# A change to a kernel

A Trainium2 kernel in raw Bass. Each change is traced through the code before it is run; then its result is given, and at the end why.

## The inputs

From the reference program:

~~~python
kernel_name = 'mk_gps_d1_gnn_r16_95bb1b'
~~~

The reference program's inputs, by name, type and shape:

~~~text
x: float32 [3125, 256]
src: int32 [100000]
dst: int32 [100000]
edge_attr_16: float32 [100000, 16]
L0_gnn_W_l: float32 [256, 256]
L0_gnn_b_l: float32 [256]
L0_gnn_W_r: float32 [256, 256]
L0_gnn_b_r: float32 [256]
L0_gnn_W_e: float32 [256, 16]
L0_gnn_att: float32 [4, 64]
L0_gnn_bias: float32 [256]
L0_mix_Wq: float32 [4, 256, 256]
L0_mix_Wk: float32 [4, 256, 256]
L0_mix_Wv: float32 [4, 256, 256]
L0_mix_Wo: float32 [4, 256, 256]
L0_mix_bo: float32 [4, 256]
L0_mix_ln1_g: float32 [4, 256]
L0_mix_ln1_b: float32 [4, 256]
L0_mix_W1: float32 [4, 256, 1024]
L0_mix_b1: float32 [4, 1024]
L0_mix_W2: float32 [4, 1024, 256]
L0_mix_b2: float32 [4, 256]
L0_mix_ln2_g: float32 [4, 256]
L0_mix_ln2_b: float32 [4, 256]
L0_ffn_Wr: float32 [256, 8]
L0_ffn_W1s: float32 [256, 1024]
L0_ffn_b1s: float32 [1024]
L0_ffn_W2s: float32 [1024, 256]
L0_ffn_b2s: float32 [256]
L0_ffn_W1p: float32 [8, 256, 1024]
L0_ffn_b1p: float32 [8, 1024]
L0_ffn_W2p: float32 [8, 1024, 256]
L0_ffn_b2p: float32 [8, 256]
~~~

## The kernel

This version passes the check below. Parts that the changes do not touch are left out, as marked.

~~~python
from contextlib import ExitStack
import numpy as np
import concourse.bass as bass
from concourse import mybir
F32 = mybir.dt.float32
I32 = mybir.dt.int32
U32 = mybir.dt.uint32
ALU = mybir.AluOpType
ACT = mybir.ActivationFunctionType
AX = mybir.AxisListType
N, D = 3125, 256
P = 125
# ... lines 13 to 22 left out
TE = 128
# ... lines 24 to 27 left out
GH = 4
HD = D // GH
GW = HD + 2
GD = GH * GW
IG = 4
BSTEPS = 7
# ... lines 34 to 39 left out
RING = 2 * BSTEPS
ROUNDS = STEPS // RING
CH = -(-IG * STEPS // 128)
ITEMS = 128 * CH
RI = IG * RING
STAGED = RI * (ROUNDS + 2)
ZSLOTS = NT * D // (IG * GD)
EARLY = 4
LTS = BSTEPS
EA0 = GD
MW = EA0 + ED + 1
WEIGH, SUM, ADD = 10, 11, 12
# ... lines 52 to 110 left out
def row(x, g, j):
    return x[:, g * GT + j, :] if isinstance(g, int) else x[:, bass.ds(g * GT + j, 1), :].rearrange("p a d -> p (a d)")
def picked(a, l):
    if isinstance(l, int):
        return a[l]
    return a[bass.ds(l, 1)].rearrange("a b c -> (a b) c" if len(a.shape) == 3 else "a b -> (a b)")
def mixer(nc, s, XS, KK, ident, w, x, xn_d, sums_d, xx_d, ln1, scale0):
    with ExitStack() as c:
        def sb(name, shape, dt=F32):
            return c.enter_context(nc.sbuf_tensor(name, shape, dt))
        def ps(name, shape):
            return c.enter_context(nc.psum_tensor(name, shape, F32))
# ... lines 123 to 212 left out
        def _(p):
# ... lines 214 to 217 left out
            def group(a, g):
                return a[:, g * GT:(g + 1) * GT, :] if isinstance(g, int) else a[:, bass.ds(g * GT, GT), :]
            def parts_of(g):
                rows = slice(g * GN, (g + 1) * GN) if isinstance(g, int) else bass.ds(g * GN, GN)
# ... lines 222 to 273 left out
        def _(pe):
            def cols(g, j):
                return slice((g * GT + j) * P, (g * GT + j + 1) * P) if isinstance(g, int) else bass.ds((g * GT + j) * P, P)
# ... lines 277 to 417 left out
        def _(a):
            for t in range(2 * GT, 4 * GT):
                a.activation(KK[:, t, :], XS[:, t, :], ACT.Copy, scale=scale0[:, t:t + 1]).then_inc(s["m_first_out"], 1)
            with a.Fori(0, DEPTH) as l:
                def rows_out(n, g, tiles):
                    for j in tiles:
                        u = NT * n + g * GT + j
                        a.wait_ge(s["m_kq_full"], TILES * l + u + 1)
                        a.activation(queries(g)[:, j, :] if n else row(KE, g, j), pH[0:P, ROWS_OF(u), 0:D], ACT.Copy).then_inc(s["m_kq_act"], 1)
# ... lines 427 to 466 left out
        def _(v):
# ... lines 468 to 479 left out
            def group_cols(g):
                return lambda k: HT[:, k, g * GN:(g + 1) * GN] if isinstance(g, int) else HT[:, k, bass.ds(g * GN, GN)]
# ... lines 482 to 512 left out
            def add_rows(l, g, base, parity, which, n):
                x = XS[:, g * GT:(g + 1) * GT, :] if isinstance(g, int) else XS[:, bass.ds(g * GT, GT), :]
# ... lines 515 to 676 left out
def graph_attention(nc, s, zone, XS, ident, x, xn_d, g, sums_d, scratch, ln1, ln1_of, scale0):
    key_d, dl_d, eat_d, ea_d, xl_d, wl_d, tl_d, breaks_d, any_d = (scratch[n] for n in ("key", "dl", "eat", "ea", "xl", "wl", "tl", "breaks", "any"))
    by_head = lambda a: a.rearrange("p (h d) -> p h d", h=GH)
    with ExitStack() as keep:
        def kept(name, shape, dt=F32):
            return keep.enter_context(nc.sbuf_tensor(name, shape, dt))
        XRW = kept("g_xr", [128, NW, GD])
# ... lines 684 to 686 left out
        attx = kept("g_attx", [128, GD])
        we = kept("g_we", [ED, GD])
        bias = kept("g_bias", [WN, D])
        with ExitStack() as c:
            XL = c.enter_context(nc.sbuf_tensor("p_xl", [WN, NW, GD], F32))
            XT = c.enter_context(nc.sbuf_tensor("p_xt", [128, KC, NW * WN], F32))
            wlr = c.enter_context(nc.sbuf_tensor("p_wlr", [128, KC, 2, GD], F32))
            blr = c.enter_context(nc.sbuf_tensor("p_blr", [WN, 2, GD], F32))
# ... lines 695 to 703 left out
            def sb(name, shape, dt=F32):
                return c.enter_context(nc.sbuf_tensor(name, shape, dt))
# ... lines 706 to 747 left out
            def _(sp):
# ... lines 749 to 783 left out
                sp.dma_start(XRW[WN:128, :, :], we[:, :].unsqueeze(1).broadcast_to([ED, NW, GD])).then_inc(s["p_we"], 16)
# ... lines 785 to 796 left out
            def _(a):
# ... lines 798 to 803 left out
                a.dma_start(blr[:, :, :], g["b_lr"].unsqueeze(0).broadcast_to([WN, 2, GD])).then_inc(s["p_b_lr"], 16)
                a.dma_start(bias[:, :], g["bias"].unsqueeze(0).broadcast_to([WN, D])).then_inc(s["p_attx"], 16)
                a.dma_start(attx[:, :], g["att_wide"].unsqueeze(0).broadcast_to([128, GD])).then_inc(s["p_attx"], 16)
                for q in range(NG):
                    a.wait_ge(s["p_t_full"], q + 1)
                    for k in range(KC):
                        ins = a.activation(XT[:, k, q * GN:(q + 1) * GN].rearrange("p (j n) -> p j n", j=GT), pT[:, GT * k:GT * k + GT, 0:P], ACT.Copy)
# ... lines 811 to 814 left out
                    for w in range(READY[q], READY[q + 1]):
                        a.wait_ge(s["p_lr"], w + 1)
                        a.activation(XL[:, w, :], pP[0:WN, w % 4, 0:GD], ACT.Copy).then_inc(s["p_xl"], 1)
# ... lines 818 to 821 left out
                for n in range(CH):
                    a.wait_ge(s["i_x"], CH + n + 1)
                    a.activation(DLX[:, n * 128:(n + 1) * 128], pX[(CH + n) % 2], ACT.Copy).then_inc(s["i_dl_out"], 1)
# ... lines 825 to 827 left out
            def _(p):
# ... lines 829 to 874 left out
                for n in range(IG * EARLY):
                    p.indirect_dma_start(out=zone[:, n * GD:(n + 1) * GD], out_offset=None, in_=xl_d,
                                         in_offset=bass.IndirectOffsetOnAxis(ap=SRCX[:, n:n + 1], axis=0)).then_inc(s["g_early"], 16)
                p.wait_ge(s["g_early"], 16 * IG * EARLY)
            @block.tensor
            def _(pe):
                def window(n, w):
                    for k in range(KC):
                        ins = pe.matmul(pP[0:WN, w % 4, 0:GD], XT[:, k, w * WN:(w + 1) * WN], wlr[:, k, n, :], start=(k == 0), stop=(k == KC - 1))
# ... lines 884 to 939 left out
            def _(v):
# ... lines 941 to 1065 left out
                for w in range(NW):
                    v.wait_ge(s["p_lr"], NW + w + 1)
                    v.tensor_tensor(XRW[0:WN, w, :], pP[0:WN, w % 4, 0:GD], blr[:, 1, :], ALU.add).then_inc(s["p_xr"], 1)
# ... lines 1069 to 1071 left out
        with ExitStack() as mid:
            ACC = mid.enter_context(nc.sbuf_tensor("g_acc", [WN, NW, MW], F32))
            with ExitStack() as c:
                def sb(name, shape, dt=F32):
                    return c.enter_context(nc.sbuf_tensor(name, shape, dt))
                ring = sb("a_g", [TE, RING - ZSLOTS, IG, GD])
# ... lines 1078 to 1080 left out
                R = sb("a_r", [TE, IG, GD])
# ... lines 1082 to 1099 left out
                pS = c.enter_context(nc.psum_tensor("a_pS", [128, IG, 512], F32))
# ... lines 1101 to 1107 left out
                def gathered(k):
                    if k < ZSLOTS:
                        return zone[:, k * IG * GD:(k + 1) * IG * GD].rearrange("p (i d) -> p i d", i=IG)
                    return ring[:, k - ZSLOTS, :, :]
                def rounds(eng, slot):
                    for t in range(RING):
                        slot(0, 0, t)
                    with nc.Fori(1, ROUNDS, engines=[eng.engine], head_slot={eng.engine: 0}) as i:
                        base = eng.snap(RING * i)
                        for t in range(RING):
# ... lines 1118 to 1121 left out
                def wait(eng, name, base, c):
                    if not isinstance(base, int) or base + c > 0:
                        eng.wait_ge(s[name], base + c)
                def exists(base, t, k):
                    return not isinstance(base, int) or 0 <= base + t + k < STEPS
                def at_start(i):
                    return isinstance(i, int) and i == 0
                def rows_landed(i, t):
                    return 64 * i if t < EARLY else 64 * i + 64
                def chain_of(i, t):
                    tau = t % BSTEPS
                    if not isinstance(i, int):
# ... lines 1134 to 1136 left out
                def four(base, c):
                    at = IG * (base + c)
                    return slice(at, at + IG) if isinstance(at, int) else bass.ds(at, IG)
                @block.sync
                def _(sp):
                    def sources(i, par, batch):
                        at = batch * BI
                        at = slice(at, at + BI) if isinstance(at, int) else bass.ds(at, BI)
# ... lines 1145 to 1150 left out
                    def breaks_of(batch, par):
                        at = batch * BI
                        at = slice(at, at + BI) if isinstance(at, int) else bass.ds(at, BI)
# ... lines 1154 to 1166 left out
                    def staged(i):
                        at = RI * i + 2 * RI
                        return slice(at, at + RI) if isinstance(at, int) else bass.ds(at, RI)
                    def slot(i, base, t):
                        if exists(base, t, 0) and t == TILES_AT:
                            wait(sp, "s_gathered", 32 * i, 0)
                            sp.dma_start(TIX[:, :], tl_d[staged(i)].unsqueeze(1)).then_inc(s["s_tiles"], 16)
                        elif exists(base, t, 0) and t == STORE_AT:
# ... lines 1175 to 1177 left out
                        elif exists(base, t, 0) and t == RING - attributes_ahead:
                            wait(sp, "s_staged", 32 * i, 0)
                        if exists(base, t, 0):
                            if t % BSTEPS == 0:
                                wait(sp, "a_scored1", base, t)
                                sources(i, 1 - t // BSTEPS, 2 * i + t // BSTEPS + 1)
                            wait(sp, "a_onehot", base, t + 1)
                            nodes_of(base, t + 2, t % 2)
                            wait(sp, "a_scored1", base, t - 2)
# ... lines 1187 to 1189 left out
                        if exists(base, t, -WEIGH):
                            wait(sp, "b_summed1", base, t - WEIGH - 1)
# ... lines 1192 to 1201 left out
                def _(p):
                    p.iota(node[:, :], pattern=[[0, 1]], base=0, channel_multiplier=1, allow_small_or_imprecise_dtypes=True).then_inc(s["a_const"], 1)
                    p.iota(nodes[:, :], pattern=[[1, WN]], base=0, channel_multiplier=0, allow_small_or_imprecise_dtypes=True).then_inc(s["a_const"], 1)
                    def slot(i, base, t):
                        if t == GATHER_AT:
                            p.wait_ge(s["s_tiles"], 16 * i + 16)
                            wait(p, "s_staged", 32 * i, 0)
# ... lines 1209 to 1215 left out
                        if at_start(i) and t < EARLY:
                            return
                        wait(p, "b_weighed", base, t + 1 - RING)
                        p.sem_inc(s["a_seen"], 1)
                        for j in range(IG):
                            n = IG * (t % BSTEPS) + j
                            if j % 2 == 0:
                                wait(p, f"a_scored{j // 2}", base, t + 1 - AHEAD)
                                p.sem_inc(s["a_seen"], 1)
                            p.indirect_dma_start(out=gathered(t)[:, j, :], out_offset=None, in_=xl_d,
                                                 in_offset=bass.IndirectOffsetOnAxis(ap=IX[:, t // BSTEPS, n:n + 1], axis=0)).then_inc(s[f"a_g{t}"], 16)
                    rounds(p, slot)
                @block.tensor
                def _(pe):
                    def slot(i, base, t):
                        scoring, summing = exists(base, t, 0), exists(base, t, -SUM)
# ... lines 1232 to 1234 left out
                        def window_rows(h, ws):
                            return XRW[:, bass.ds(ws[h], 1), :].rearrange("p a d -> p (a d)")
                        def scores_of_first(ws):
                            wait(pe, "a_gated0", base, t)
                            for j in (0, 1):
                                o = pS[0:TE, j, 0:GD]
                                pe.matmul(o, lt[:, j, :], window_rows(0, ws), start=True, stop=False)
                                ins = pe.matmul(o, ident[:, :], gathered(t)[:, j, :], start=False, stop=True)
                            ins.then_inc(s["a_scored0"], 1)
                        def scores_of_second(ws):
                            wait(pe, "a_filled", base, t + 1)
                            for j in (2, 3):
                                ins = pe.matmul(pS[0:TE, j, 0:GD], lt[:, j, :], window_rows(1, ws), start=False, stop=True, skip_group_check=True)
                            ins.then_inc(s["a_scored1"], 1)
                        def sums(h):
                            b = (t - SUM) % 2
                            wait(pe, f"b_added{h}", base, t - SUM)
                            for j in (2 * h, 2 * h + 1):
                                ins = pe.matmul(pM[0:WN, h, 0:MW], OH[:, b, j, :], M[:, b, j, :], start=(j == 2 * h), stop=(j == 2 * h + 1))
                            ins.then_inc(s[f"b_summed{h}"], 1)
                        if scoring:
                            both = pe.value_load(WP[0:1, (slice(base + t, base + t + 1) if isinstance(base, int) else bass.ds(base + t, 1))],
                                                 min_val=0, max_val=1023)
                            ws = [pe.snap(both & 31).with_bounds(min_val=0, max_val=NW - 1), pe.snap(both >> 5).with_bounds(min_val=0, max_val=NW - 1)]
                            wait(pe, "a_onehot", base, t + 1)
                            pe.wait_ge(s[f"a_eat{t % LTS}"], 32 * i + 16 * (t // LTS) + 16)
                            if not (at_start(i) and t < EARLY):
                                pe.wait_ge(s[f"a_g{t}"], rows_landed(i, t))
                            scores_of_first(ws)
                        if tau == 0:
                            wait(pe, "a_alpha", base, t)
                            pe.transpose(pA[0:CP, 0:TE], AX_[:, par, :, :].rearrange("p h i -> p (h i)"), ident[:, :]).then_inc(s["c_turned"], 1)
                        elif tau == 3:
                            pe.wait_ge(s["c_p"], n)
                            pe.wait_ge(s["c_cl"], n)
                            for d in range(2):
                                ins = pe.transpose(pY[0:TE, 256 + d * CP:256 + (d + 1) * CP], PC[:, d, :], ident[0:CP, 0:CP])
                            ins.then_inc(s["c_back"], 1)
                        if scoring:
                            scores_of_second(ws)
                        if tau == 1:
                            pe.wait_ge(s["c_rowscan"], n)
                            for d in range(2):
                                ins = pe.matmul(pY[0:CP, 240 + d:241 + d], ST[0:1, par, d, d:d + CP], one[:, :], start=True, stop=True)
                            ins.then_inc(s["c_cols"], 1)
                        if summing:
                            ts = (t - SUM) % RING
                            wait(pe, "b_weighed", base, t - SUM + 1)
                            if i is ROUNDS and t - 1 < WEIGH:
                                pe.wait_ge(s["b_shared"], t)
                            wait(pe, "b_onehot", base, t - SUM + 1)
                            pe.wait_ge(s[f"b_ea{(t - SUM) % 2}"], 112 * (i if t >= SUM else i - 1) + 16 * (ts // 2) + 16)
                            sums(0)
                        if tau == 0:
                            pe.wait_ge(s["c_scan"], n)
                            wait(pe, "c_pcx", n, -1)
                            rows = [by_item(pY[0:1, d * CP:(d + 1) * CP]) for d in range(2)]
                            eye = by_item(ident[0:CP, 0:CP])[:, :, 0:BI]
                            pe.matmul(rows[0][:, :, 1:], FB[:, 0, TE - 1:TE], eye, start=True, stop=True)
                            pe.matmul(rows[0][:, :, 0], one[:, :], by_item(ST[0:1, 1 - par, 0, 0:CP])[:, :, BI], start=True, stop=True)
                            pe.matmul(rows[1][:, :, BI], one[:, :], low[:, :], start=True, stop=True)
                            pe.matmul(rows[1][:, :, 0:BI], FB[:, 1, 0:1], eye, start=True, stop=True).then_inc(s["c_rows"], 1)
                        if summing:
                            sums(1)
                        if tau == 2:
                            pe.wait_ge(s["c_diff"], n)
                            pe.matmul(pA[0:1, 0:GH], FB[:, 0, 0:1], by_item(ident[0:CP, 0:CP])[:, :, 0], start=True, stop=True).then_inc(s["c_new"], 1)
                        elif tau == 4:
                            pe.wait_ge(s["c_fade"], n)
                            row = OH[0:1, (t - SUM) % 2, 0, :]
                            pe.matmul(pA[0:WN, 0:GH], row, fade[:, :], start=True, stop=False)
                            pe.matmul(pA[0:WN, 0:GH], row, minus[:, :], start=False, stop=True).then_inc(s["c_scale"], 1)
                    for j in (2, 3):
                        ins = pe.matmul(pS[0:TE, j, 0:GD], ident[:, :], XRW[:, 0, :], start=True, stop=True)
                    ins.then_inc(s["a_opened"], 1)
                    pe.wait_ge(s["a_const"], 7)
                    rounds(pe, slot)
                    tail(slot)
                @block.scalar
                def _(a):
# ... lines 1315 to 1325 stand in the diff
                                         pY[0:TE, 256:256 + 2 * CP].rearrange("p (d h i) -> p d h i", d=2, h=GH)[:, :, :, 0:BI], ACT.Copy).then_inc(s["c_pcx"], 1)
                            a.wait_ge(s["c_pcx"], n)
                        elif tau == 4:
                            a.wait_ge(s["c_less"], n)
                            a.activation(fade[:, :], fade[:, :], ACT.Exp).then_inc(s["c_fade"], 1)
                        if exists(base, t, -WEIGH):
                            ts = (t - WEIGH) % RING
                            of, m = PCX[:, ts // BSTEPS, :, :, :], M[:, t % 2, :, :]
                            first = IG * (ts % BSTEPS)
                            wait(a, "b_summed1", base, t - WEIGH - 1)
                            a.activation(m[:, :, 0:GD].rearrange("p i (h d) -> p i h d", h=GH)[:, :, :, HD:GW], of[:, first:first + IG, :, :], ACT.Copy)
                            for j in range(IG if exists(base, t, 0) else IG // 2):
                                for h in range(GH):
                                    part = slice(h * GW, h * GW + HD)
                                    ins = a.activation(m[:, j, part], gathered(ts)[:, j, part], ACT.Copy, scale=of[:, first + j, h, 0:1])
                            ins.then_inc(s["b_weighed"], 1)
# ... lines 1342 to 1348 stand in the diff
                def _(v):
                    v.memset(M[:, :, :, MW - 1:MW], 1.0).then_inc(s["a_const"], 1)
                    v.memset(ST[:, :, :, :], LOW)
                    v.memset(AX_[:, :, :, :], 0.0)
                    v.memset(BR[:, :, :, :], 0.0)
                    v.memset(ANY[:, :, :, :, :], LOW).then_inc(s["a_const"], 1)
                    v.memset(one[:, :], 1.0).then_inc(s["a_const"], 1)
                    v.memset(low[:, :], LOW).then_inc(s["a_const"], 1)
                    v.memset(minus[:, :], -1.0).then_inc(s["a_const"], 1)
                    v.wait_ge(s["a_const"], 7)
                    flat = ACC[:, :, :].rearrange("p w m -> p (w m)")
                    CLEARED = (2, 3, 4, 5, 6, 9, 10)
                    CLEAR_W = NW // len(CLEARED)
                    def onehot(i, t):
# ... lines 1363 to 1368 stand in the diff
                        par = 1 if odd else 0
                        scores = pA[0:CP, 0:TE]
                        def gate(h):
                            wait(v, f"a_scored{h}", base, t + 1)
                            v.scalar_tensor_tensor(out=R[:, 2 * h:2 * h + 2, :], in0=pS[0:TE, 2 * h:2 * h + 2, 0:GD], scalar=0.0,
                                                   in1=attx[:, :].unsqueeze(1).broadcast_to([TE, 2, GD]), op0=ALU.max, op1=ALU.mult).then_inc(s[f"a_gated{h}"], 1)
                        def add(h, at):
                            wait(v, f"b_summed{h}", base, t - ADD + 1)
                            wait(v, f"b_added{1 - h}", base, t - ADD + h)
                            w = flat[:, bass.ds(at[h].with_bounds(min_val=0, max_val=(NW - 1) * MW), MW)]
                            v.tensor_tensor(w, w, pM[0:WN, h, 0:MW], ALU.add).then_inc(s[f"b_added{h}"], 1)
                        if adding:
                            q = base + (t - ADD)
                            both = v.value_load(WP[0:1, (slice(q, q + 1) if isinstance(q, int) else bass.ds(q, 1))], min_val=0, max_val=1023)
                            at = [v.snap((both & 31) * MW), v.snap((both >> 5) * MW)]
                        if tau == 5:
                            v.wait_ge(s["c_scale"], n)
                            wait(v, "b_added1", base, t - ADD)
                            w = flat[:, bass.ds(at[0].with_bounds(min_val=0, max_val=(NW - 1) * MW), GD)].rearrange("p (h d) -> p h d", h=GH)[:, :, 0:HD + 1]
                            v.scalar_tensor_tensor(out=w, in0=pA[0:WN, 0:GH].unsqueeze(2).broadcast_to([WN, GH, HD + 1]), scalar=1.0,
                                                   in1=w, op0=ALU.add, op1=ALU.mult).then_inc(s["c_faded"], 1)
                            if not scoring:
                                v.wait_ge(s["c_faded"], n)
                        if at_start(i) and t in CLEARED:
                            at_w = CLEAR_W * CLEARED.index(t)
                            v.memset(ACC[:, at_w:at_w + CLEAR_W, :], 0.0).then_inc(s["b_zeroed"], 1)
                        elif at_start(i) and t == ADD:
                            v.wait_ge(s["b_zeroed"], len(CLEARED))
                        if scoring and tau == 5:
                            onehot(i + (t + 1) // RING, (t + 1) % RING)
                            v.wait_ge(s["c_faded"], n)
                        if adding:
                            add(0, at)
                        if scoring and tau != 5:
                            onehot(i + (t + 1) // RING, (t + 1) % RING)
                        if adding:
                            add(1, at)
                        if scoring:
                            wait(v, "a_alpha", base, t)
                            gate(0)
                        if tau == 0:
                            v.wait_ge(s["c_turned"], n)
                            v.wait_ge(s[f"c_breaks{par}"], 96 * i + (0 if odd else 96))
                            v.tensor_tensor_scan(FB[:, 0, :], BR[:, par, 0, :], scores, LOW, ALU.add, ALU.max)
                            v.tensor_tensor_scan(FB[:, 1, ::-1], BR[:, par, 1, ::-1], scores[:, ::-1], LOW, ALU.add, ALU.max).then_inc(s["c_scan"], 1)
                        elif tau == 2:
                            v.wait_ge(s["c_max"], n)
                            v.tensor_tensor(FB[:, 1, :], scores, FB[:, 0, :], ALU.subtract).then_inc(s["c_diff"], 1)
                        elif tau == 3:
                            v.wait_ge(s["c_new"], n)
# ... lines 1419 to 1424 stand in the diff
                            v.wait_ge(s["c_pcx"], (STEPS + t - WEIGH) // BSTEPS + 1)
                            wait(v, "b_summed1", base, t - WEIGH - 1)
                            heads_of = lambda r: r.rearrange("p i (h d) -> p i h d", h=GH)[:, :, :, 0:HD]
                            v.tensor_tensor(heads_of(M[:, t % 2, 2:4, 0:GD]), heads_of(gathered(ts)[:, 2:4, :]),
                                            PCX[:, ts // BSTEPS, first:first + 2, :, 0:1].broadcast_to([TE, 2, GH, HD]), ALU.mult).then_inc(s["b_shared"], 1)
                        if weighing:
                            wait(v, "b_summed1", base, t - WEIGH - 1)
                            v.tensor_tensor(OH[:, t % 2, :, :], nodes[:, :].unsqueeze(1).broadcast_to([TE, IG, WN]),
                                            DLX[:, four(base, t - WEIGH)].unsqueeze(2).broadcast_to([TE, IG, WN]), ALU.is_equal).then_inc(s["b_onehot"], 1)
                        if tau == 1:
                            v.wait_ge(s["c_cols"], n)
                            v.tensor_copy(IN[:, :], pY[0:CP, 240:242]).then_inc(s["c_init"], 1)
                            v.wait_ge(s["c_init"], n)
                            v.sem_inc(s["c_seen"], 1)
                            v.tensor_tensor_scan(FB[:, 0, :], BR[:, par, 0, :], scores, IN[:, 0:1], ALU.add, ALU.max)
                            v.tensor_tensor_scan(FB[:, 1, ::-1], BR[:, par, 1, ::-1], scores[:, ::-1], IN[:, 1:2], ALU.add, ALU.max).then_inc(s["c_rescan"], 1)
                        elif tau == 2:
                            v.scalar_tensor_tensor(out=PC[:, 1, :], in0=BR[:, par, 1, :], scalar=1.0 / LOW, in1=FB[:, 0, :],
                                                   op0=ALU.mult, op1=ALU.mult).then_inc(s["c_cl"], 1)
                        elif tau == 3:
                            v.wait_ge(s["c_step"], n)
                            v.tensor_scalar(fade[:, :], fade[:, :], 0.0, None, ALU.min).then_inc(s["c_less"], 1)
                        if scoring:
                            wait(v, "a_gated1", base, t + 1)
                            i0 = IG * (t % BSTEPS)
                            v.tensor_reduce(AX_[:, t // BSTEPS, :, i0:i0 + IG].rearrange("p h i -> p i h"), R[:, :, :].rearrange("p i (h d) -> p i h d", h=GH),
                                            AX.X, ALU.add).then_inc(s["a_alpha"], 1)
                        if tau == 0:
                            v.wait_ge(s["c_rows"], n)
                            for d, way in enumerate((1, -1)):
                                ins = v.tensor_tensor_scan(ST[0:1, par, d, 0:CP][:, ::way], ANY[0:1, par, d, :, :].rearrange("p h i -> p (h i)")[:, ::way],
                                                           pY[0:1, d * CP:(d + 1) * CP][:, ::way], LOW, ALU.add, ALU.max)
                            ins.then_inc(s["c_rowscan"], 1)
                        elif tau == 1:
# ... lines 1459 to 1464 stand in the diff
                def sb(name, shape, dt=F32):
                    return c.enter_context(nc.sbuf_tensor(name, shape, dt))
                XL = sb("e_xl", [WN, NW, GD])
                EO = sb("e_own_scores", [WN, NW, GD])
                deg1 = sb("e_deg1", [WN, NW])
                laT = sb("e_laT", [128, NW * WN])
                S = sb("e_s", [WN, NW, D])
                la = S[:, :, 0:128]
                own = sb("e_own", [WN, NW, GH])
                none = sb("e_none", [WN, NW])
                cmax = sb("e_cmax", [WN, NW, GH])
                m = sb("e_m", [WN, NW, GH])
                e12 = sb("e_e12", [WN, 2, NW, GH])
                den = sb("e_den", [WN, NW, GH])
                pL = c.enter_context(nc.psum_tensor("e_pL", [128, 2, 512], F32))
                pE = c.enter_context(nc.psum_tensor("e_pE", [128, 6, 512], F32))
                LW, EW = 4, 2
                SUMS = 3
                HALF, QUARTER = NW // 2, NW // 4
                PAIRS_H = HALF // EW
                block = c.enter_context(nc.Block())
                wide = lambda a: a.rearrange("p w (h d) -> p (w h) d", h=GH)[:, :, 0:HD]
                heads = lambda a: a.rearrange("p w (h d) -> p (w h) d", h=GH)
                column = lambda k: ACC[:, :, 0:GD].rearrange("p w (h d) -> p w h d", h=GH)[:, :, :, HD + k]
                @block.sync
                def _(sp):
                    for n in range(4):
                        at = slice(n * NW // 4, (n + 1) * NW // 4)
                        sp.dma_start(XL[:, at, :], xl_d.rearrange("(w p) d -> p w d", p=WN)[:, at, :]).then_inc(s[f"e_xl{n}"], 16)
                    for k, v1 in enumerate(ln1_of):
                        sp.dma_start(ln1[:, k, :], v1).then_inc(s["e_ln1"], 16)
                    for q in range(NG):
                        sp.dma_start(XS[:, q * GT:(q + 1) * GT, :], xn_d[:, q * GT:(q + 1) * GT, :]).then_inc(s["e_xs"], 16)
                    for n in range(4):
                        at = slice(n * QUARTER, (n + 1) * QUARTER)
                        sp.wait_ge(s["e_silu"], n + 1)
                        sp.dma_start(sums_d.rearrange("(w p) d -> p w d", p=WN)[:, at, :], S[:, at, :]).then_inc(s["e_stored"], 16)
                    sp.wait_ge(s["e_stored"], 64)
                    sp.wait_ge(s["e_xs"], 16 * NG)
                    sp.wait_ge(s["e_ln1"], 32)
                @block.tensor
                def _(pe):
                    def turned(n):
                        if n >= 2:
                            pe.wait_ge(s["e_laT"], n - 1)
                        for i in range(LW):
                            ins = pe.transpose(pL[:, n % 2, i * WN:(i + 1) * WN], la[:, LW * n + i, :], ident[0:WN, 0:WN])
                        ins.then_inc(s["e_lt"], 1)
                    def sums(n):
                        pe.wait_ge(s["e_laT"], EW * n // LW + 1)
                        pe.wait_ge(s[f"e_xl{(EW * n + EW - 1) * 4 // NW}"], 16)
                        if n >= SUMS:
                            pe.wait_ge(s["e_gated"], n - SUMS + 1)
                        for i in range(EW):
                            w = EW * n + i
                            o = pE[0:WN, EW * (n % SUMS) + i, 0:GD]
                            pe.matmul(o, laT[:, w * WN:(w + 1) * WN], XRW[:, w, :], start=True, stop=False)
                            ins = pe.matmul(o, ident[0:WN, 0:WN], XL[:, w, :], start=False, stop=True)
                        ins.then_inc(s["e_sum"], 1)
                    pe.wait_ge(s["e_la"], 1)
                    pe.wait_ge(s["e_eye"], 1)
                    turned(0)
                    for n in range(NW // LW):
                        if n + 1 < NW // LW:
                            turned(n + 1)
                        for k in range(LW // EW):
                            sums(LW // EW * n + k)
                @block.scalar
                def _(a):
                    a.activation(la[:, :, 0:WN], ident[0:WN, 0:WN].unsqueeze(1).broadcast_to([WN, NW, WN]), ACT.Copy).then_inc(s["e_eye"], 1)
                    for n in range(NW // LW):
                        a.wait_ge(s["e_lt"], n + 1)
                        a.activation(laT[:, n * LW * WN:(n + 1) * LW * WN], pL[:, n % 2, 0:LW * WN], ACT.Copy).then_inc(s["e_laT"], 1)
                    def exps(n):
                        at = slice(n * HALF, (n + 1) * HALF)
                        a.wait_ge(s["e_less"], n + 1)
                        a.activation(e12[:, :, at, :], e12[:, :, at, :], ACT.Exp).then_inc(s["e_exp"], 1)
                    def own_rows(q):
                        for w in range(q * QUARTER, (q + 1) * QUARTER):
                            for h in range(GH):
                                part = slice(h * GW, h * GW + HD)
                                ins = a.activation(EO[:, w, part], XL[:, w, part], ACT.Copy, scale=e12[:, 1, w, h:h + 1])
# ... lines 1547 to 1560 left out
                def _(v):
# ... lines 1562 to 1573 left out
                    def pair_gate(n):
                        v.wait_ge(s["e_sum"], n + 1)
                        v.scalar_tensor_tensor(out=two(EO, n), in0=pE[0:WN, EW * (n % SUMS):EW * (n % SUMS) + EW, 0:GD], scalar=0.0,
                                               in1=attx[0:WN, :].unsqueeze(1).broadcast_to([WN, EW, GD]), op0=ALU.max, op1=ALU.mult).then_inc(s["e_gated"], 1)
# ... lines 1578 to 1606 left out
                    def weighed(n):
                        at = slice(n * QUARTER, (n + 1) * QUARTER)
                        v.wait_ge(s["e_sumgate"], n // 2 + 1)
                        then(v.tensor_tensor(of_heads(S[:, at, :]), of_heads(ACC[:, at, 0:GD])[:, :, :, 0:HD],
# ... lines 1611 to 1635 left out
def experts(nc, s, XS, NR, ident, w, out, nr_d, y_d):
    with ExitStack() as c:
        def sb(name, shape, dt=F32):
            return c.enter_context(nc.sbuf_tensor(name, shape, dt))
        def ps(name, shape):
            return c.enter_context(nc.psum_tensor(name, shape, F32))
# ... lines 1642 to 1686 left out
        before = room[:, :].rearrange("p (b e) -> p b e", e=EXPERTS)
# ... lines 1688 to 1698 left out
        base = sb("f_base", [P, EXPERTS])
# ... lines 1700 to 1710 left out
        def landed(b, h):
            if not isinstance(b, int):
# ... lines 1713 to 1719 left out
        def single(b):
            return isinstance(b, int) and b >= PAIRS
# ... lines 1722 to 1732 left out
        def _(sp):
# ... lines 1734 to 1739 left out
            def load_b2(b, h):
                e = sp.value_load(table[0:1, 0, (slice(b, b + 1) if isinstance(b, int) else bass.ds(b, 1))], min_val=0, max_val=EXPERTS - 1)
# ... lines 1742 to 1751 left out
            def load_w1(b, h):
                e = sp.value_load(table[0:1, 0, (slice(b, b + 1) if isinstance(b, int) else bass.ds(b, 1))], min_val=0, max_val=EXPERTS - 1)
# ... lines 1754 to 1826 left out
        def _(pe):
# ... lines 1828 to 1874 left out
            def rows_block(b, h):
                e8 = pe.value_load(table[0:1, 1, (slice(b, b + 1) if isinstance(b, int) else bass.ds(b, 1))],
# ... lines 1877 to 1936 left out
        def _(a):
# ... lines 1938 to 1941 left out
            def gelus(G, slot, hid, n):
                if not (isinstance(G, int) and G < 2):
# ... lines 1944 to 1952 left out
        def _(v):
# ... lines 1954 to 2084 left out
            def block_rows(b, h):
                if not isinstance(b, int) or b >= 2:
# ... lines 2087 to 2123 left out
def gps_layer(nc, a, out):
    with ExitStack() as c:
# ... lines 2126 to 2131 left out
        scratch = {"key": dram("key_d", (ITEMS * TE + 2,)), "dl": dram("dl_d", (ITEMS, TE)),
                   "eat": dram("eat_d", (STAGED, ED * TE)), "ea": dram("ea_d", (STAGED, ED * TE)), "tl": dram("tl_d", (STAGED,), I32),
                   "xl": dram("xl_d", (NW * WN, GD)), "wl": dram("wl_d", (ITEMS,), I32),
# ... lines 2135 to 2159 left out
def laid_out(inputs):
# ... lines 2161 to 2171 left out
    def wide(v):
        v = v.reshape(v.shape[:-1] + (GH, HD))
        return np.pad(v, ((0, 0),) * (v.ndim - 1) + ((0, GW - HD),)).reshape(v.shape[:-2] + (GD,))
    w_lr = np.stack([wide(a[f"L0_gnn_W_{n}"].T) for n in "lr"], 1)
    d["gnn_W_lr"] = w_lr.reshape(KC, 128, 2, GD).transpose(1, 0, 2, 3)
# ... lines 2177 to 2199 left out
~~~

## The check

Each version is built for the chip and then run in the instruction-level simulator with its race detector on. The run must end, and the outputs must be finite and agree with the reference within bounds. A version can fail by a data race, a semaphore race, a deadlock, NaN or inf, wrong values, a read of memory that it has not written, or a refusal by the build. The simulator fills memory that was never written with NaN and refuses most reads of bytes that still belong to an earlier tile. The race detector takes semaphore waits and drains, with what follows from them, as order. Queue order serves between TensorE's matmuls and transposes, except in the row-tile case below; on another engine it does not order a compute instruction's write after an earlier compute instruction's read, whatever the distance. It also counts as data races, when nothing orders them, two engines on one PSUM bank and 32-partition quadrant, reads included; two matmuls from different row tiles of one tiling mode into one bank and quadrant; and two Pool instructions in which different Q7 cores both read or both write the same 16 partitions, the cores being counted from each operand's start partition. A wait on an engine's compute instruction covers its earlier compute instructions. Most reads of SBUF or PSUM bytes last written under another tensor's name are refused, padding included.

## Change 1, to the kernel above

~~~diff
--- before.py
+++ after.py
@@ -1315,11 +1315,6 @@
                     def slot(i, base, t):
                         tau, odd, n = chain_of(i, t)
                         par = 1 if odd else 0
-                        if exists(base, t, 0):
-                            if not (at_start(i) and t < EARLY):
-                                a.wait_ge(s[f"a_g{t}"], rows_landed(i, t))
-                            wait(a, "a_gated1", base, t)
-                            a.activation(pS[0:TE, 2:4, 0:GD], gathered(t)[:, 2:4, :], ACT.Copy).then_inc(s["a_filled"], 1)
                         if tau == 3:
                             a.wait_ge(s["c_back"], n)
                             a.activation(PCX[:, par, :, :, :].rearrange("p i h d -> p d h i"),
@@ -1342,7 +1337,6 @@
                         if tau == 2:
                             a.wait_ge(s["c_diff"], n)
                             a.activation(PC[:, 0, :], FB[:, 1, :], ACT.Exp).then_inc(s["c_p"], 1)
-                    a.wait_ge(s["a_opened"], 1)
                     rounds(a, slot)
                     tail(slot)
                 @block.vector
@@ -1363,6 +1357,11 @@
                         k = t % 2
                         v.wait_ge(s[f"a_db{k}"], 112 * i + 16 * (t // 2) + 16)
                         v.tensor_scalar(LT[0:WN, t % LTS, :, :], DB[:, k, :, :], node[0:WN, 0:1], None, ALU.is_equal).then_inc(s["a_onehot"], 1)
+                    def seed(i, at, t):
+                        if not isinstance(at, int) or at >= EARLY:
+                            v.wait_ge(s[f"a_g{t}"], rows_landed(i, t))
+                        wait(v, "a_gated1", at, 0)
+                        v.tensor_copy(pS[0:TE, 2:4, 0:GD], gathered(t)[:, 2:4, :]).then_inc(s["a_filled"], 1)
                     def slot(i, base, t):
                         scoring, adding, weighing = exists(base, t, 0), exists(base, t, -ADD), exists(base, t, -WEIGH)
                         tau, odd, n = chain_of(i, t)
@@ -1419,6 +1418,7 @@
                             v.tensor_tensor(fade[:, :], by_item(ST[0:1, 1 - par, 0, 0:CP])[:, :, BI], pA[0:1, 0:GH], ALU.subtract).then_inc(s["c_step"], 1)
                         if scoring:
                             gate(1)
+                            seed(i + (t + 1) // RING, base + t + 1, (t + 1) % RING)
                         if weighing and not scoring:
                             ts = (t - WEIGH) % RING
                             first = IG * (ts % BSTEPS) + 2
@@ -1459,6 +1459,8 @@
                             v.wait_ge(s["c_rescan"], n)
                             v.tensor_tensor(FB[:, 0, :], FB[:, 0, :], FB[:, 1, :], ALU.max).then_inc(s["c_max"], 1)
                     onehot(0, 0)
+                    v.wait_ge(s["a_opened"], 1)
+                    seed(0, 0, 0)
                     rounds(v, slot)
                     tail(slot)
             with ExitStack() as c:
~~~

### Trace

1. The hunks in order.
 - Hunk 1 removes from the ScalarE slot the guarded wait on `a_g{t}`, the wait on `a_gated1`, and the Copy of `gathered(t)[:, 2:4, :]` into `pS[0:TE, 2:4, 0:GD]` that increments `a_filled`.
 - Hunk 2 removes ScalarE's `a_opened` wait.
 - Hunk 3 adds `seed(i, at, t)` on VectorE, with the same waits, a `tensor_copy` to the same two PSUM banks, and the `a_filled` increment.
 - Hunk 4 calls `seed` for step `base + t + 1` after `gate(1)` whenever `scoring` holds.
 - Hunk 5 adds the `a_opened` wait and `seed(0, 0, 0)` before `rounds(v, slot)`.

2. Is the new operation legal? `pS` and `gathered` are F32, and both sides have shape [128, 2, GD] with GD = 4*66 = 264. The copy has one SBUF input and an fp32 PSUM output. The Trainium skill's PSUM page allows VectorE writes of 4-byte dtypes. No memory is allocated, so no space sum arises.

3. Does the accumulation still work after a VectorE seed? Before the rounds, PE runs `pe.matmul(pS[0:TE, j, 0:GD], ident..., start=True, stop=True)` for j = 2, 3, which sets the bits on those columns. `scores_of_second` then uses `start=False`. The skill's PSUM page says that VectorE and ScalarE writes leave `has_written` alone and that a matmul without the first flag adds where the bit is set. The engine swap keeps the sum.

4. First trips. `seed(0, 0, 0)` waits `a_opened` >= 1, then copies from `zone`, which the earlier block's Pool filled and waited for with `p.wait_ge(s["g_early"], 16 * IG * EARLY)`. Its `wait(v, "a_gated1", 0, 0)` emits nothing, since 0 + 0 is not above 0. `a_filled` becomes 1. PE at step 0 waits `a_filled` >= 1, multiplies, and raises `a_scored1` to 1. VectorE's `gate(1)` waits for that and raises `a_gated1` to 1. Then `seed(0, 1, 1)` waits `a_gated1` >= 1, so the gate's read of banks 2 and 3 is complete before the copy overwrites them.

5. Steps 1, 2 and 3 have `at` below EARLY = 4 and skip the gather wait. Step 4 waits `a_g4` >= `rows_landed(0, 4)` = 64, which is four increments of 16 from Pool's four gathers in round 0. Pool's return covers only `t < EARLY`, so those are issued.

6. Can a PSUM conflict occur between PE and the new write? PE's write for step T follows `a_filled` >= T+1; the gate follows `a_scored1` >= T+1; the next seed follows `a_gated1` >= T+1. That chain closes banks 2 and 3. Banks 0 and 1 are not touched by the seed.

7. ScalarE's removed gather wait also stood before its later weighing reads of `gathered(ts)`. Is that order lost? The weighing at slot t concerns step t-10. ScalarE waits `b_summed1` >= t-11 there, which counts the sums of steps up to t-12. `of` comes from PCX, and ScalarE's `c_back` wait for that batch comes before the weighing. `c_back` is reached through alpha reductions on VectorE, which follow the gates of that batch, which follow PE's gather waits. The chain that turns scores into PCX therefore follows the landed rows.

8. Can Pool overwrite a row that the seed is still reading? For j = 2, 3 Pool waits `a_scored1` >= `base + t + 1 - AHEAD`. `a_scored1` for a step follows `a_filled` for that step, hence the seed's read. The value of AHEAD stands in lines left out; `a_filled` of step T-14 also precedes `b_weighed` of T-14 through the alpha chain of step 7, and Pool waits `b_weighed` >= T-13. The reuse is closed either way.

9. Middle trip, round 5, t = 13: the call is `seed(6, 84, 0)`. The wait is `a_g0` >= `rows_landed(6, 0)` = 64*6 = 384. Slot 0 has its Pool gathers in rounds 1 to 6 (round 0 returned early), giving 6*64 = 384 once round 6's gathers land. Pool is free to run ahead into round 6, so this is met.

10. What of the last scored step? Pool's block ends with `rounds(p, slot)` and no `tail(slot)`, while the loop is `nc.Fori(1, ROUNDS, ...)`. PE needs gathers for every scored step, so steps beyond RING*ROUNDS could never be fed; with `ROUNDS = STEPS // RING`, STEPS equals RING*ROUNDS. The last scored step is therefore t = 13 of round ROUNDS-1.

11. In that trip `base` is a snapped register, so `exists(base, 13, 0)` is true at build time and the unrolled t = 13 body is the same in every loop trip. It calls `seed(i + 1, base + 14, 0)`. `at` is not an int, so the gather wait is present: `a_g0` >= 64*(i+1) = 64*ROUNDS.

12. How high does `a_g0` go? The printed increment is the one gather line in Pool's slot, four per round at t = 0, in rounds 1 to ROUNDS-1: 64*(ROUNDS-1). Round 0 contributes nothing because of `if at_start(i) and t < EARLY: return`. The need exceeds the supply by 64.

13. Does a spare gather close this, as it does for `onehot` one step ahead? `onehot` also runs for step STEPS, but its `a_db` data come from sync's `nodes_of(base, t + 2, t % 2)`, which loads ahead of the step. The Pool line gathers into `gathered(t)` for its own t, and its reuse wait `base + t + 1 - RING` confirms that it serves step base+t. Lines 1209 to 1215 are left out; they stand before the early return, and a slot-0 gather there would break the 64-per-round count that PE's `rows_landed` uses.

14. The removed ScalarE code and PE's wait are guarded by `exists(base, t, 0)` for their own step, so they never asked for step STEPS. The new call is one step ahead with no such guard. VectorE stops at this wait in round ROUNDS-1, before `b_onehot` and the alpha reduction of the last step. PE's tail then waits on `a_alpha` and `b_added`, and ScalarE on `c_back`; nobody can raise `a_g0`.

15. Weighing: PSUM order, seed value and row reuse are all closed on the printed waits, so no race comes first. The unguarded look-ahead is certain on every schedule: VectorE waits for ever for round ROUNDS of slot 0. The forecast is a deadlock.

Verdict before the run: it deadlocks (chance of passing: 4 in 100).

### Result

The version deadlocked.

~~~text
DeadlockException: Deadlock detected!
simulate(): machine quiescent with 19 timeline(s) still parked — deadlock:
  core 0 I-1489: parked on SemWait { wait: SyncWait { sync_type: semaphore, id: 183, ant_name: Some("b_summed1"), wait_mode: sem_ge_imm, wait_value: Some(200), wait_reg: None }, receive_overhead_ns: 0 }
  core 0 I-3406: parked on SemWait { wait: SyncWait { sync_type: semaphore, id: 204, ant_name: Some("a_alpha"), wait_mode: sem_ge_imm, wait_value: Some(210), wait_reg: None }, receive_overhead_ns: 29 }
  core 0 I-3931: parked on SemWait { wait: SyncWait { sync_type: semaphore, id: 183, ant_name: Some("b_summed1"), wait_mode: sem_ge_imm, wait_value: Some(200), wait_reg: None }, receive_overhead_ns: 8 }
[cut]
~~~

## Trying a fix

Steps 10 to 12 and 14 found this fault. The wait for `a_alpha` 210 is PE's in tail slot 0, which needs VectorE's last reduction; `b_summed1` 200 belongs to slot 211. VectorE's own wait is not visible before the cut. Slot 0 must seed only inside an existing step.

~~~diff
--- before.py
+++ after.py
@@ -1365,4 +1365,6 @@
                     def slot(i, base, t):
                         scoring, adding, weighing = exists(base, t, 0), exists(base, t, -ADD), exists(base, t, -WEIGH)
+                        if scoring and t == 0:
+                            seed(i, base, t)
                         tau, odd, n = chain_of(i, t)
                         par = 1 if odd else 0
@@ -1419,5 +1421,6 @@
                         if scoring:
                             gate(1)
-                            seed(i + (t + 1) // RING, base + t + 1, (t + 1) % RING)
+                            if t + 1 < RING:
+                                seed(i, base + t + 1, t + 1)
                         if weighing and not scoring:
                             ts = (t - WEIGH) % RING
@@ -1461,5 +1464,4 @@
                     onehot(0, 0)
                     v.wait_ge(s["a_opened"], 1)
-                    seed(0, 0, 0)
                     rounds(v, slot)
                     tail(slot)
~~~

Each of the 210 steps now gets exactly one seed, and the tail gets none, so `a_g0` is asked for at most 64*(ROUNDS-1). The seed of slot 0 runs slightly later, after `a_gated1` of the step before, and PE still needs `a_filled` only for its own step. No space or semaphore is added. The remaining risk is a race report that the deadlock hid, perhaps on ScalarE's reads of gathered rows, whose order step 7 takes from the chain through `c_back`. Chance of passing: 87 in 100.

The patched version passed the check.

The run confirms that the seeds now match the existing steps and that the feared race on ScalarE's reads of gathered rows was not reported; the patched version was not run on a chip. The patch cures the fault and keeps the Copy on VectorE. It gives up the look-ahead of slot 0 alone: that seed now follows slot 13's weighing and `tensor_reduce`. The hunks were not tested one by one.

## Why change 1 failed

The rule is that the waits of a look-ahead call must be met for the step it serves, so either the producer must also supply that step, or the guard has to test it. It comes from the code's counts. The call of `onehot` one step ahead is still under the guard of the current step in the patched version, which passed, so a guard on the served step is not needed where its data are supplied. Before the change, the Copy stood in its own step's slot under `exists(base, t, 0)`, which protected it. The skill's hang page lists unsatisfiable semaphore waits as a cause of hangs, so a chip would hang too (not run).

The trace in hindsight. Steps 11 and 12 decided it, and their counts hold. Step 14 is false in its aftermath: "ScalarE on `c_back`". That wait is at tau 3, slot 213; ScalarE must already stop at slot 211 on its own wait for `b_summed1`. PE likewise parks on `a_alpha`, ahead of any tail wait on `b_added`. Step 7 leans on `chain_of`, partly left out; the patched version's pass supports its conclusion. Step 13 leans on unseen Pool lines; the deadlock fits its reading that no gather there feeds slot 0 for the round after the last. Step 10's inference that STEPS equals RING*ROUNDS fits 210 = 14*15.

To carry over. When work moves to a look-ahead call, run it for the last existing step and compare the semaphore count it asks for with the producer's total. A guard on the current step does not by itself cover the next one: guard the served step, or make sure that its data are produced.
